# A change to a kernel

A Trainium2 kernel in raw Bass. Each change is traced through the code before it is run; then its result is given, and at the end why.

## The inputs

From the reference program:

~~~python
kernel_name = 'mk_xattn_seq_d1_seqx_r2_80a393'
~~~

The reference program's inputs, by name, type and shape:

~~~text
x: float32 [16, 512, 512]
ctx_1024: float32 [16, 512, 512]
L0_xattn_Wq: float32 [512, 512]
L0_xattn_bq: float32 [512]
L0_xattn_Wk: float32 [512, 512]
L0_xattn_bk: float32 [512]
L0_xattn_Wv: float32 [512, 512]
L0_xattn_bv: float32 [512]
L0_xattn_Wo: float32 [512, 512]
L0_xattn_bo: float32 [512]
L0_xattn_ln1_g: float32 [512]
L0_xattn_ln1_b: float32 [512]
L0_xattn_W1: float32 [512, 2048]
L0_xattn_b1: float32 [2048]
L0_xattn_W2: float32 [2048, 512]
L0_xattn_b2: float32 [512]
L0_xattn_ln2_g: float32 [512]
L0_xattn_ln2_b: float32 [512]
~~~

## The kernel

This version passes the check below. Parts that the changes do not touch are left out, as marked.

~~~python
import numpy as np
import concourse.bass as bass
from concourse import mybir
from contextlib import ExitStack
F32 = mybir.dt.float32
F32R = mybir.dt.float32r
BF16 = mybir.dt.bfloat16
U32 = mybir.dt.uint32
F16 = mybir.dt.float16
ALU = mybir.AluOpType
ACT = mybir.ActivationFunctionType
AX_X = mybir.AxisListType.X
P = 128
HEADS = 16
MASKED = -1e30
LN_EPS = 1e-5
PROB_BITS = 10
NORM_BOUND = 24.0
HALF_TOP = 16384.0
SUM_TOP = 8192.0
BACK = 2
class Item:
    def __init__(self, n):
        self.n, self.parity = n, n % 2
def due(window, slot, slots, items, first, span=1):
    for back in range(BACK + 1):
        k = slot + slots * back - first
        if 0 <= k < span and 0 <= window - back < items:
            yield Item(window - back), k
def after_first(steps):
    return [(item, k) for item, k in steps if item.n]
def wait_for(eng, sem, per, item, c):
    if per * item.n + c > 0:
        eng.wait_ge(sem, per * item.n + c)
def side_by_side(first, second, start, pace):
    at = 0
    for _ in first:
        at += 1
        if at > start and (at - start) % pace == 0:
            next(second)
    for _ in second:
        pass
class Bounds:
    def __init__(self, nc, stack, w1, w2, b1, g1, be1):
        def sb(name, shape, dt=F32):
            return stack.enter_context(nc.sbuf_tensor(name, shape, dt))
        def sem(name):
            return stack.enter_context(nc.semaphore(name))
        self.w1, self.w2 = (w.rearrange("r (c n) -> (r c) n", n=512) for w in (w1, w2))
        self.pairs = w2.shape[0] // (2 * P)
        self.w2_halves = nc.dram_tensor("w2_halves", [P, self.pairs, 2, 7, 256], F16, kind="Internal").ap()
# ... lines 52 to 62 left out
        self.scale = sb("scale", [P, 4])
# ... lines 64 to 68 left out
        self.rows = nc.dram_tensor("scan_rows", [P, 4], F32, kind="Internal").ap()
# ... lines 70 to 76 left out
        self.halves_stored = sem("w2_halves_stored")
# ... lines 78 to 82 left out
    def tiles(self, step):
        w, k = (self.w2, step) if step < self.pairs else (self.w1, step - self.pairs)
        return [w[(2 * k + n) * P:(2 * k + n + 1) * P, :] for n in (1, 0)]
    def mixes(self, raw):
        block = raw[:, :, :].rearrange("p i (h n) -> p (i h) n", n=256)
        half = raw[:, :, :].bitcast(F16).rearrange("p i (h n) -> p (i h) n", n=512)
        return block, ((block[:, 4:7, :], self.mix_hi[:, :, :], half[:, 4:7, 0:256]),
                       (block[:, 0:4, :], half[:, 4:8, 256:512], half[:, 0:4, 0:256]))
    def column(self, step):
        return 1 if step < self.pairs else 0
def attention(nc, stack, xT, cT, weights, biases, ctx_rows, stored, load_first, load_vectors, bounds):
    B, D, S = xT.shape
    KT = D // P
    GROUPS = HEADS // 4
    HD = D // HEADS
    QT = S // P
    VW = 3 * HD + 2
    SLOTS = 12 * GROUPS
    SCALE = float(HD) ** -0.5
    PROB_BIAS = PROB_BITS * float(np.log(2.0))
    assert D == S == 512 and HD == 32 and B % 2 == 0 and B > BACK
    CTX_LOAD = 18
    CTX_SPLIT = 24
    X_LOAD = 28
    X_SPLIT = 37
    LIN = 32
    OUT = LIN + 4
    MAX_AT = LIN + 25
    ROW_AT = MAX_AT + 11
    ST_AT = ROW_AT + 6
    PV_AT = ST_AT + 3
    UNITS = [("v", 0), ("v", 1), ("k", 0), ("q", 0), ("v", 2), ("k", 1), ("q", 1), ("v", 3),
             ("k", 2), ("q", 2), ("k", 3), ("q", 3)]
    KQ_INDEX = {u: n for n, u in enumerate(u for u in UNITS if u[0] != "v")}
    GROUP_READY = {t: OUT + 4 * UNITS.index(("q", t)) + 1 for t in range(GROUPS)}
    FIRST_LOADS = LIN + 4 * UNITS.index(("v", QT - 1)) + 5 - SLOTS
    VECTOR_LOADS = GROUP_READY[GROUPS - 1] - SLOTS + 1
    SCAN_LOAD = 42
    SCAN_LOOK = SLOTS + 2
    MIX = SLOTS - 2
    HALF_HI = (SLOTS + 6, SLOTS + 12)
    HALF_LO = (SLOTS + 7, SLOTS + 13)
    HALF_STORE = (SLOTS + 8, SLOTS + 14)
    SCANS = 2
    MAX_UNITS = [(0, (0, 1, 2, 3)), (1, (0, 1)), (1, (2, 3)), (2, (0,)), (2, (1,)), (2, (2,)), (2, (3,)),
                 (3, (0,)), (3, (1,)), (3, (2,)), (3, (3,))]
    NMAX = len(MAX_UNITS)
    ST_UNITS = [((0, 0),), ((1, 0), (3, 3 * P)), ((2, 0),)]
    ST_WIDTH = [4 * P, 4 * P, 2 * P]
    FIRST = ("v", "c", "k", "q")
    FIRST_SPLITS = {at: [(w, j) for j in range(KT)] for w, at in (("k", LIN + 1), ("q", LIN + 5))}
    FIRST_TURN = [("v", j // 2) if j % 2 == 0 else ("c", j // 2) for j in range(2 * KT)]
    SHARED_MOVES = 2
    NCHUNK = 2 * KT
    CONSTS = 5 + 6 + 3 + 2
    RAW = KT
    PROBS = 4
    def sem(name):
        return stack.enter_context(nc.semaphore(name))
    with ExitStack() as held:
        def sb(name, shape, dt):
            return held.enter_context(nc.sbuf_tensor(name, shape, dt))
        with ExitStack() as place:
            place.enter_context(nc.sbuf_tensor("first_at", [P, 4, KT, S], F32))
            first = place.enter_context(nc.sbuf_tensor("first", [P, len(FIRST), KT, S], F32))
# ... lines 148 to 152 left out
        W = {w: sb(f"w{w}", [P, 2, KT, D], F32R) for w in "vkq"}
        raw = sb("raw", [P, RAW, D], F32)
        V = sb("V", [P, 2, QT, HEADS, VW], BF16)
        vf = sb("vf", [P, D], F32)
        heads = sb("heads", [P, GROUPS, 2, 4, S], F32R)
        maxima = sb("maxima", [P, 2, QT, 4], F32)
# ... lines 159 to 162 left out
        bias = {"k": sb("bk", [P, GROUPS], F32), "q": sb("bq", [P, GROUPS], F32)}
        identb = sb("identb", [P, P], BF16)
        mask_q = sb("mask_q", [P, S], BF16)
        mask_q0 = sb("mask_q0", [P, 4, P], BF16)
        mask_k = sb("mask_k", [P, 2, P], BF16)
        mask_k0 = sb("mask_k0", [P, 1, P], BF16)
        lin_ps = held.enter_context(nc.psum_tensor("lin_ps", [P, 2, 512], F32))
        max_ps = held.enter_context(nc.psum_tensor("max_ps", [P, 2, 512], F32))
        st_ps = held.enter_context(nc.psum_tensor("st_ps", [P, 2, 512], F32))
        o_ps = held.enter_context(nc.psum_tensor("o_ps", [P, 2, 512], F32))
    consts = sem("consts")
# ... lines 174 to 176 left out
    raw_loaded = [sem(f"raw_loaded{i}") for i in range(RAW)]
    hi_done = sem("hi_done")
    lo_done = sem("lo_done")
    lin_step = sem("lin_step")
    kq_hi = sem("kq_hi")
    lin_out = sem("lin_out")
# ... lines 183 to 185 left out
    heads_loaded = [sem(f"heads_loaded{t}") for t in range(GROUPS)]
    max_done = sem("max_done")
    max_passed = sem("max_passed")
    max_read = sem("max_read")
# ... lines 190 to 192 left out
    st_done = sem("st_done")
    exp_done = sem("exp_done")
    pl_done = sem("pl_done")
    pv_done = sem("pv_done")
    o_step = sem("o_step")
    o_out = sem("o_out")
    def chunk_of(kind, j):
        return {"c": 3 * KT, "x": 4 * KT}[kind] + j
    firsts = {"v": W["v"], "c": acts["c"], "k": W["k"], "q": W["q"]}
    def first_tile(kind):
        return FIRST.index(kind)
    def first_split(chunks, split_chunk):
        for kind, j in chunks:
            g = first_tile(kind)
            n = FIRST_TURN.index((kind, j)) if kind in "vc" else g * KT + j
            split_chunk(n, first_loaded[g * KT + j], first[:, g, j, :], firsts[kind][:, :, j, :])
    def heads_moves(t):
        for part in range(3):
            for i in range(4):
                four = stage[32 * i:32 * i + 32, t % 2, :, :, :].rearrange("p a b n -> p (a b) n")
                pick = (four[:, 0:3:2, :], four[:, 1:3, :], four[:, 0:4:3, :])[part]
                yield heads[32 * part:32 * part + 32, t, :, i, :].bitcast(F32), pick.bitcast(F32)
    def sync(sp):
# ... lines 216 to 228 left out
        for src, at in bounds.small_at:
            sp.dma_start(bounds.small[:, at], src).then_inc(bounds.small_loaded, 16)
        def source(a, item, j):
            return a[item.n, j * P:(j + 1) * P, :]
        for window in range(B + BACK):
            for s in range(SLOTS):
                for item, _ in due(window, s, SLOTS, B, SCAN_LOAD):
                    for n, src in enumerate(bounds.tiles(item.n)):
                        wait_for(sp, lo_done, NCHUNK, item, chunk_of("x", n) + 1)
                        sp.dma_start(raw[:, n, :], src).then_inc(raw_loaded[n], 16)
                if (window, s) == (B, SCAN_LOOK - SLOTS + 2):
                    sp.wait_ge(bounds.kept, B)
                    sp.dma_start(bounds.rows, bounds.top[:, :]).then_inc(bounds.spread, 16)
                    sp.wait_ge(bounds.spread, 16)
                    sp.dma_start(raw[:, 0, :], bounds.rows.rearrange("p c -> (p c)").rearrange("(a n) -> a n", a=1)
                                 .to_broadcast([P, 4 * P])).then_inc(bounds.gathered, 16)
                for t in range(GROUPS):
                    for item, _ in due(window, s, SLOTS, B, GROUP_READY[t]):
                        wait_for(sp, lin_out, len(UNITS), item, UNITS.index(("q", t)) + 1)
                        wait_for(sp, st_done, SLOTS, item, 12 * t + 12 - SLOTS)
                        for n, (dst, src) in enumerate(heads_moves(t)):
                            if item.n == 0 and t < SHARED_MOVES and n % 2:
                                continue
                            sp.dma_start(dst, src).then_inc(heads_loaded[t], 16)
                for g, at in enumerate((slice(4, 7), slice(0, 4))):
                    for item, _ in due(window, s, SLOTS, B, HALF_STORE[g]):
                        if item.n >= bounds.pairs:
                            continue
                        _, parts = bounds.mixes(raw)
                        for part, ready in ((0, bounds.half_hi), (1, bounds.half_lo)):
                            wait_for(sp, ready, 2, item, g + 1)
                            sp.dma_start(bounds.w2_halves[:, item.n, part, at, :], parts[g][1 + part]
                                         ).then_inc(bounds.halves_stored, 16)
                if (window, s) == (B, FIRST_LOADS):
                    sp.wait_ge(lin_step, SLOTS * (B - 1) + 4 * UNITS.index(("v", QT - 1)) + 4)
                    for i in range(2):
                        sp.wait_ge(stored[i], 32 * GROUPS // 2)
                    load_first(sp)
                if (window, s) == (B, VECTOR_LOADS):
                    sp.wait_ge(lin_step, SLOTS * B)
                    load_vectors(sp)
                for j in range(KT):
                    for item, _ in after_first(due(window, s, SLOTS, B, CTX_LOAD + j)):
                        src = source(cT, item, j)
                        wait_for(sp, lo_done, NCHUNK, item, chunk_of("x", j) + 1 - NCHUNK)
                        if j < SCANS:
                            wait_for(sp, bounds.seen, SCANS, item, 2)
                        if item.n <= bounds.pairs:
                            wait_for(sp, bounds.halves_stored, 64, item, 0)
                        sp.dma_start(raw[:, j, :], src).then_inc(raw_loaded[j], 16)
                    for item, _ in after_first(due(window, s, SLOTS, B, X_LOAD + 2 * j)):
                        src = source(xT, item, j)
                        wait_for(sp, lo_done, NCHUNK, item, chunk_of("c", j) + 1)
                        sp.dma_start(raw[:, j, :], src).then_inc(raw_loaded[j], 16)
                for t in range(GROUPS):
                    for item, _ in due(window, s, SLOTS, B, PV_AT + 12 * t + 14):
# ... lines 285 to 288 left out
                        wait_for(sp, o_out, HEADS, item, 4 * t + 4)
                        sp.dma_start(dst[1:P, 0, :], src[1:P, 0, :]).then_inc(stored[t % 2], 16)
                        sp.dma_start(dst[:, 1:QT, :], src[:, 1:QT, :]).then_inc(stored[t % 2], 16)
                for t in range(GROUPS):
# ... lines 293 to 300 left out
    def gpsimd(pool):
        zeros = osum[:, 0:2, :].rearrange("p q d -> p (q d)").bitcast(BF16)
        pool.memset(onorm[0:B, 0, :, :, :].rearrange("p q h d -> p (q h d)"), 0.0).then_inc(consts, 1)
        pool.memset(osum[:, 0:2, :], 0.0).then_inc(consts, 1)
        pool.wait_ge(consts, 2)
        pool.memset(heads[96:98, :, 1, :, :].bitcast(F32), 1.0).then_inc(consts, 1)
        pool.wait_ge(consts, 3)
        pool.memset(V[:, :, :, :, 3 * HD:VW], 1.0).then_inc(consts, 1)
        pool.wait_ge(consts, 4)
        pool.affine_select(out=identb[:, :], in_=zeros, compare_op=ALU.not_equal, fill=1.0,
                           base=0, pattern=[[-1, P]], channel_multiplier=1).then_inc(consts, 1)
        pool.memset(mask_q[:, 0:S - P], 0.0).then_inc(consts, 1)
        pool.affine_select(out=mask_q[:, S - P:S], in_=zeros, compare_op=ALU.is_gt, fill=MASKED,
                           base=0, pattern=[[-1, P]], channel_multiplier=1).then_inc(consts, 1)
        for i in range(4):
            pool.affine_select(out=mask_q0[:, i, :], in_=zeros, compare_op=ALU.is_gt, fill=MASKED,
                               base=0, pattern=[[-1, P]], channel_multiplier=1).then_inc(consts, 1)
        for tile, n in ((mask_k, 2), (mask_k0, 1)):
            for i in range(n):
                pool.affine_select(out=tile[:, i, :], in_=zeros, compare_op=ALU.is_gt, fill=MASKED,
                                   base=0, pattern=[[1, P]], channel_multiplier=-1).then_inc(consts, 1)
        pool.wait_ge(consts, CONSTS - 2)
        pool.memset(mask_q0[0:1, :, 0:1], 0.0).then_inc(consts, 1)
        pool.memset(mask_k0[0:1, :, 0:1], 0.0).then_inc(consts, 1)
        for window in range(B + BACK):
            for s in range(SLOTS):
# ... lines 327 to 349 left out
    def scalar(act):
        def split(item, kind, j):
            wait_for(act, raw_loaded[j], 48 if j < SCANS else 32, item, 16 if kind == "x" else 0)
            act.activation(acts[kind][:, 0, j, :], raw[:, j, :], ACT.Copy).then_inc(hi_done, 1)
        def split_first(n, loaded, src, parts):
            act.wait_ge(loaded, 16)
            act.activation(parts[:, 0, :], src, ACT.Copy).then_inc(hi_done, 1)
        first_split(FIRST_TURN, split_first)
        for window in range(B + BACK):
            for s in range(SLOTS):
# ... lines 360 to 382 left out
                for t in range(SHARED_MOVES):
                    if s + SLOTS * window == GROUP_READY[t]:
                        act.wait_ge(lin_out, UNITS.index(("q", t)) + 1)
                        for n, (dst, src) in enumerate(heads_moves(t)):
                            if n % 2:
                                act.dma_start(dst, src).then_inc(heads_loaded[t], 16)
                for j in range(KT):
                    for item, _ in after_first(due(window, s, SLOTS, B, CTX_SPLIT + 2 * j)):
                        wait_for(act, lin_step, SLOTS, item, 4 * UNITS.index(("k", 3)) + j + 1 - SLOTS)
                        split(item, "c", j)
                    for item, _ in due(window, s, SLOTS, B, X_SPLIT + 2 * j):
                        wait_for(act, lin_step, SLOTS, item, 4 * UNITS.index(("q", 3)) + j + 1 - SLOTS)
                        split(item, "x", j)
                for g in range(2):
# ... lines 397 to 419 left out
    def vector(dve):
        def split(item, kind, j):
            wait_for(dve, hi_done, NCHUNK, item, chunk_of(kind, j) + 1)
            dve.tensor_tensor(acts[kind][:, 1, j, :], raw[:, j, :], acts[kind][:, 0, j, :], ALU.subtract
                              ).then_inc(lo_done, 1)
        def split_first(n, loaded, src, parts):
            dve.wait_ge(hi_done, n + 1)
            dve.tensor_tensor(parts[:, 1, :], src, parts[:, 0, :], ALU.subtract).then_inc(lo_done, 1)
        first_split(FIRST_TURN, split_first)
        dve.memset(bounds.top[:, 0:SCANS], 0.0).then_inc(bounds.cleared, 1)
        def scales(dve):
# ... lines 431 to 454 left out
            dve.wait_ge(bounds.step, 12)
            dve.tensor_tensor(evac[:, 0:1], evac[:, 2:3], scale[:, 3:4], ALU.mult).then_inc(bounds.ready, 1)
            dve.tensor_scalar(bounds.less[:, :], evac[:, 3:4], -1.0, None, ALU.mult).then_inc(bounds.ready, 1)
        for window in range(B + BACK):
            for s in range(SLOTS):
                if window == 0:
                    first_split(FIRST_SPLITS.get(s, []), split_first)
                if (window, s) == (0, SLOTS - 1):
                    dve.wait_ge(bounds.small_loaded, 16 * len(bounds.small_at))
                    for column, at in ((2, bounds.b1_part), (3, bounds.norm_part)):
                        dve.tensor_reduce(bounds.top[:, column:column + 1], bounds.small[:, at], AX_X, ALU.max,
                                          apply_absolute_value=True).then_inc(bounds.seen, 1)
                for item, _ in due(window, s, SLOTS, B, SCAN_LOOK):
                    for n in range(SCANS):
                        wait_for(dve, raw_loaded[n], 48, item, 32)
                    wait_for(dve, bounds.kept, 1, item, 0)
                    dve.tensor_reduce(bounds.part[:, :], raw[:, 0:SCANS, :].rearrange("p i n -> p (i n)"), AX_X, ALU.max,
# ... lines 472 to 524 left out
                for t in range(GROUPS):
                    for item, _ in due(window, s, SLOTS, B, ROW_AT + 12 * t):
# ... lines 527 to 532 left out
                        dve.scalar_tensor_tensor(out=lo.bitcast(F32R), in0=by_head, scalar=-1.0, in1=hi,
                                                 op0=ALU.mult, op1=ALU.subtract).then_inc(neg_step, 1)
                        wait_for(dve, neg_step, 2 * GROUPS, item, 2 * t + 2)
                        wait_for(dve, rows_loaded[t % 2], 128, item, 64 * (t // 2))
                        dve.transpose(rows[:, t % 2, :].bitcast(U32),
                                      negmax_parts[:, :, :, :].rearrange("p c h q -> p (c h q)").bitcast(U32)
                                      ).then_inc(rows_ready, 1)
                for j in range(KT):
                    for item, _ in after_first(due(window, s, SLOTS, B, CTX_SPLIT + 2 * j + 2)):
                        split(item, "c", j)
                    for item, _ in due(window, s, SLOTS, B, X_SPLIT + 2 * j + 2):
                        split(item, "x", j)
                for n, (kind, t) in enumerate(UNITS):
                    if kind == "v":
# ... lines 547 to 567 left out
                for t in range(GROUPS):
                    for item, k in due(window, s, SLOTS, B, MAX_AT + 12 * t, 12):
                        if k < NMAX:
                            q, hs = MAX_UNITS[k]
                            n = NMAX * t + k
                            if k == 0:
                                wait_for(dve, rows_ready, GROUPS, item, t - 1)
                            wait_for(dve, max_done, NMAX * GROUPS, item, n + 1)
                            w = P * (q + 1)
                            scores = max_ps[:, (MAX_AT + 12 * t + k) % 2, 0:len(hs) * w]
                            scores = scores.rearrange("p (h n) -> p h n", n=w)
                            if q == 0:
                                dve.tensor_reduce(maxima[:, t % 2, q, :], scores, AX_X, ALU.max
                                                  ).then_inc(max_read, 1)
                                continue
                            dve.sem_inc(max_passed, 1)
                            for a, h in enumerate(hs):
                                last = dve.tensor_tensor_reduce(
                                    out=scores[:, a, :], in0=scores[:, a, :], in1=mask_q[:, S - w:S], scale=1.0,
                                    scalar=MASKED, op0=ALU.add, op1=ALU.max, accum_out=maxima[:, t % 2, q, h:h + 1])
                            last.then_inc(max_read, 1)
                yield
    def tensor(pe):
        def scores_for_max(item, t, k):
# ... lines 592 to 594 left out
            if item.n == 0 and (t, k) == (0, 0):
                pe.wait_ge(consts, CONSTS)
            if k == 0:
                wait_for(pe, heads_loaded[t], 192, item, 192)
            wait_for(pe, max_read, NMAX * GROUPS, item, (n, n - 2)[k] if k < 2 else n - 1)
            w = P * (q + 1)
            if q == 0:
                pe.matmul(max_ps[:, bank, :], identb[:, :], mask_q0[:, :, :], start=True, stop=False,
                          skip_group_check=True)
            for a, i in enumerate(hs):
                last = pe.matmul(max_ps[:, bank, a * w:(a + 1) * w], heads[0:96, t, 0, i, q * P:(q + 1) * P],
                                 heads[0:96, t, 1, i, 0:w], start=(q > 0 and a == 0), stop=(a == len(hs) - 1),
                                 skip_group_check=True)
            last.then_inc(max_done, 1)
        def linear(window, s):
            for n, (kind, t) in enumerate(UNITS):
                a = acts["x" if kind == "q" else "c"]
                for item, j in due(window, s, SLOTS, B, LIN + 4 * n, 4):
                    first = item.n == 0
                    if n == 0 and first:
                        pe.wait_ge(lo_done, FIRST_TURN.index(("c", j)) + 1)
                    elif n in (0, UNITS.index(("q", 0))):
                        wait_for(pe, lo_done, NCHUNK, item, chunk_of("cx"[n > 0], j) + 1)
                    elif first and (kind, t) == ("k", 0) and j == 0:
                        pe.wait_ge(lo_done, 3 * KT)
                    if j == 0:
                        wait_for(pe, lin_out, len(UNITS), item, n - 1)
                    for m, (aw, aa) in enumerate(((0, 0), (0, 1), (1, 0))):
                        if kind == "v":
                            last = pe.matmul(lin_ps[:, n % 2, :], a[:, aw, j, t * P:(t + 1) * P],
                                             W[kind][:, aa, j, :], start=(j == 0 and m == 0),
                                             stop=(j == KT - 1 and m == 2))
                        else:
                            last = pe.matmul(lin_ps[:, n % 2, :], W[kind][:, aw, j, t * P:(t + 1) * P],
                                             a[:, aa, j, :], start=(j == 0 and m == 0),
                                             stop=(j == KT - 1 and m == 2))
                    last.then_inc(lin_step, 1)
        def maximum_scores(window, s):
            for t in range(GROUPS):
                for item, k in due(window, s, SLOTS, B, MAX_AT + 12 * t, 12):
                    if k < NMAX:
                        scores_for_max(item, t, k)
# ... lines 637 to 669 left out
        def masks(window, s, opens):
            for item, k in due(window, s, SLOTS, B, ST_AT, SLOTS):
                unit = ST_UNITS[k % 3]
                tiles = st_ps[:, k % 2, :].rearrange("p (c n) -> p c n", n=P)[:, 0:KT:unit[-1][1] // P or KT, :]
                if opens:
                    wait_for(pe, exp_done, SLOTS, item, k + 1 - 2)
                last = pe.matmul(tiles, identb[:, :], mask_k[:, 0:len(unit), :] if k % 3 else mask_k0[:, :, :],
                                 start=opens, stop=not opens, skip_group_check=True)
                if not opens:
                    last.then_inc(st_done, 1)
        for window in range(B + BACK):
# ... lines 681 to 696 left out
    programs.row_stores = 32 * GROUPS // 2
# ... lines 698 to 700 left out
    programs.heads_read = [(st_done, SLOTS * (B - 1) + 12 * (t + 1)) for t in range(GROUPS)]
    programs.probs_read = (pv_done, SLOTS * B)
    programs.lin_read = (lin_out, len(UNITS) * B)
    programs.max_read = (max_read, NMAX * GROUPS * B)
    programs.st_read = (exp_done, SLOTS * B)
    programs.o_read = (o_out, HEADS * B)
    return programs
class Programs:
    def __init__(self, sync, gpsimd, scalar, vector, tensor):
        self.sync, self.gpsimd, self.scalar, self.vector, self.tensor = sync, gpsimd, scalar, vector, tensor
FRONT_VECTORS = ("bo", "g1", "be1")
BACK_VECTORS = ("b2", "g2", "be2")
class Early:
    def __init__(self, nc, stack, d):
        self.FIRST, self.RAW, self.U = 4, 6, 2
        with ExitStack() as place:
            def sb(name, shape, dt=F32):
                return place.enter_context(nc.sbuf_tensor(name, shape, dt))
# ... lines 719 to 724 left out
        self.stored = [stack.enter_context(nc.semaphore(f"stored{i}")) for i in range(2)]
        self.raw_loaded = [stack.enter_context(nc.semaphore(f"w_loaded{i}")) for i in range(self.RAW)]
        self.o_loaded = [stack.enter_context(nc.semaphore(f"o_loaded{u}")) for u in range(self.U)]
        self.x_loaded = stack.enter_context(nc.semaphore("x_loaded"))
        self.columns_loaded = stack.enter_context(nc.semaphore("columns_loaded"))
        self.front_loaded = stack.enter_context(nc.semaphore("front_loaded"))
        self.back_loaded = stack.enter_context(nc.semaphore("back_loaded"))
    def load_blocks(self, sp, u, rows, loaded):
        for b in range(P // 32):
            src = rows.rearrange("(a t) (j b f) -> b t j a f", t=32, f=32, b=P // 32)[b]
            dst = self.o_in[32 * b:32 * b + 32, u, :].rearrange("t (j a f) -> t j a f", f=32, a=P // 32)
            sp.dma_start(dst, src).then_inc(loaded[u], 16)
    def load_tokens(self, sp, ctx_rows, x):
        for u in range(self.U):
            self.load_blocks(sp, u, ctx_rows[u * P:(u + 1) * P, :], self.o_loaded)
        sp.dma_start(self.x_in[:, :, :], x.rearrange("(u p) n -> p u n", p=P)).then_inc(self.x_loaded, 16)
    def load_first(self, sp, ctx_rows, x, wo, columns):
        T = self.U * P
        for n in range(self.FIRST):
            sp.dma_start(self.raw[:, n, :], wo[n * P:(n + 1) * P, :]).then_inc(self.raw_loaded[n], 16)
        self.load_tokens(sp, ctx_rows[0:T, :], x[0:T, :])
        for tile, src in columns:
            sp.dma_start(tile[:, :], src).then_inc(self.columns_loaded, 16)
    def load_vectors(self, sp, vectors):
        for names, loaded in ((FRONT_VECTORS, self.front_loaded), (BACK_VECTORS, self.back_loaded)):
            for v in names:
                src = vectors[v].rearrange("(a n) -> a n", a=1)
                sp.dma_start(self.vec[v][:, :], src.to_broadcast([P, src.shape[1]])).then_inc(loaded, 16)
def feed(nc, stack, ctx_rows, x, wo, w1, w2, b1c, bvc, early, out, bounds, before):
    N, D = x.shape
    FF = w1.shape[1]
    KT, FT = D // P, FF // P
    U = early.U
    T = U * P
    CHUNKS = N // T
    SLOTS = FT
    assert early.FIRST == KT
    assert D == 512 and FT == 16 and N % T == 0 and CHUNKS % 2 == 0 and CHUNKS > BACK
    LOAD = 0
    ADD_BO = 2
    OTR = 2
    PROJ = 5
    RES = 6
# ... lines 768 to 774 left out
    STORE = RES2 + 9
    W1Q = FF // 512
    RAW = early.RAW
    PAIRS = FT // 2
    PRODUCTS = 7
    HALVES = ((0, 1, 2, 3), (4, 5, 6))
    BLOCK = (0, 3, 1, 2, 4, 5, 6)
    HS = 4
    HF = 3
    W2_LOAD_AT = (7, 7, 13, 19, 22)
    def sem(name):
        return stack.enter_context(nc.semaphore(name))
    raw, o_in, x_in, vec = early.raw, early.o_in, early.x_in, early.vec
    raw_loaded, o_loaded, x_loaded = early.raw_loaded, early.o_loaded, early.x_loaded
    front_loaded, back_loaded = early.front_loaded, early.back_loaded
    x1_rows = nc.dram_tensor("x1_rows", [T, D], F32, kind="Internal").ap()
    with ExitStack() as held:
        def sb(name, shape, dt=F32):
            return held.enter_context(nc.sbuf_tensor(name, shape, dt))
        def skip(name, nbytes):
            sb(name, [P, nbytes], mybir.dt.uint8)
# ... lines 796 to 807 left out
        hs = sb("hs", [P, HS, 2, PRODUCTS, P], F16)
        skip("over_V", 25088 - 12288 + 2048 - 14336)
        hf = sb("hf", [P, HF, PRODUCTS + 2, P])
        W2 = sb("W2", [P, PAIRS, 2, PRODUCTS, 256], F16)
# ... lines 812 to 820 left out
        front = held.enter_context(nc.psum_tensor("front", [P, 2, 512], F32))
        h_ps = held.enter_context(nc.psum_tensor("h_ps", [P, 2, 512], F32))
        acc = held.enter_context(nc.psum_tensor("acc", [P, 4, 512], F32))
    w_hi = sem("w_hi")
    w_lo = sem("w_lo")
    w2_loaded = [sem(f"w2_loaded{p}") for p in range(PAIRS)]
# ... lines 827 to 859 left out
    def w1_chunks(f):
        return KT + 4 * (f // (FT // W1Q)) + KT
    def heads_group(p):
        end = 13824 + 2 * PRODUCTS * 512 * (p + 1)
        return min((end - 1) // 16384, 4)
    W2_LOAD = [W2_LOAD_AT[heads_group(p)] for p in range(PAIRS)]
    def split_slot(n):
        return n if n < KT else PROJ + n - KT
    def raw_slot(n):
        k = n % RAW
        return raw[:, k, :] if k < early.FIRST else more_raw[:, k - early.FIRST, :]
    def part_of(n, part):
        return chunks[n][1][:, part, :]
    def weights_due(window, slot, behind=0):
        if window <= BACK:
            return [n for n in range(len(chunks)) if split_slot(n) + behind == slot + SLOTS * window]
        return []
    LNS = 2 * U + 4
# ... lines 878 to 880 left out
    BV_AT = PROJ - 1
    bv_parts = turned[:, 1, :, :, 0:P]
    def sync(sp):
        def token_rows(a, item):
            return a[item.n * T:(item.n + 1) * T, :]
        for window in range(CHUNKS + BACK):
            for s in range(SLOTS):
# ... lines 888 to 904 left out
                if (window, s) == (0, 0):
                    sp.wait_ge(*before.inputs_read)
                    for n in range(early.FIRST, RAW):
                        sp.dma_start(raw_slot(n), chunks[n][0]).then_inc(raw_loaded[n], 16)
                for p in range(PAIRS):
                    if (window, s) == (W2_LOAD[p] // SLOTS, W2_LOAD[p] % SLOTS):
                        sp.wait_ge(*(before.heads_read + [before.o_read])[heads_group(p)])
                        sp.wait_ge(bounds.halves_stored, 64 * PAIRS)
                        if heads_group(p) == 4:
                            for i in range(2):
                                sp.wait_ge(early.stored[i], before.row_stores * (CHUNKS // 2))
                        sp.dma_start(W2[:, p, :, :, :], bounds.w2_halves[:, p, :, :, :]).then_inc(w2_loaded[p], 16)
                for n in weights_due(window, s, 1):
                    if n + RAW < len(chunks):
                        sp.wait_ge(w_lo, n + 1)
                        sp.dma_start(raw_slot(n), chunks[n + RAW][0]).then_inc(raw_loaded[n % RAW], 16)
                for item, _ in due(window, s, SLOTS, CHUNKS, STORE):
                    dst = token_rows(out, item).rearrange("(u p) n -> p u n", p=P)
                    wait_for(sp, ln_out[1], U, item, U)
                    sp.dma_start(dst, y[:, :, :]).then_inc(y_stored, 16)
                yield
        sp.wait_ge(y_stored, 16 * CHUNKS)
    def gpsimd(pool):
        for window in range(CHUNKS + BACK):
# ... lines 929 to 956 left out
    def scalar(act):
        def root(norm, item):
            wait_for(act, ln_var[norm], 1, item, 1)
            act.activation(sd[:, norm, :], ve[:, norm, :], ACT.Sqrt).then_inc(ln_sd[norm], 1)
        for window in range(CHUNKS + BACK):
            for s in range(SLOTS):
                for kind, at in ((0, OTR), (1, X1_TURN)):
                    for u in range(U):
                        for item, _ in due(window, s, SLOTS, CHUNKS, at + (1 + 2 * u, u)[kind]):
# ... lines 966 to 974 left out
                            else:
                                wait_for(act, ctx_turned, U, item, u + 1)
                                if item.n == 0 and u == 0:
                                    act.wait_ge(*before.outputs_staged)
                                wait_for(act, proj_done, U, item, -U)
                                if item.n == 1:
                                    act.wait_ge(bv_done, 1)
                            act.activation(both[:, 0, :, :], block_turned[:, :, :], ACT.Copy).then_inc(turned_hi, 1)
                if (window, s) == (0, OTR + 1):
                    act.wait_ge(early.columns_loaded, 32)
                    act.activation(bv_parts[:, 0, :, :], bvc[:, :].unsqueeze(2).to_broadcast([P, KT, P]), ACT.Copy
                                   ).then_inc(bv_hi, 1)
                for n in weights_due(window, s):
                    act.wait_ge(raw_loaded[n % RAW], 16 * (n // RAW + 1))
                    if n == 0:
                        act.wait_ge(*before.inputs_read)
                    if n == KT:
                        act.wait_ge(bounds.ready, 2)
                    if n < KT:
                        act.activation(part_of(n, 0), raw_slot(n), ACT.Copy).then_inc(w_hi, 1)
                    else:
                        act.activation(part_of(n, 0), raw_slot(n), ACT.Copy, scale=scale_w1).then_inc(w_hi, 1)
                for item, _ in due(window, s, SLOTS, CHUNKS, NORM1):
                    root(0, item)
# ... lines 999 to 1022 left out
        def statistics(norm, item, u, tile):
            dve.bn_stats(stats[:, norm, u, :], tile).then_inc(ln_step[norm], 1)
        def variance(norm, item, tiles):
            wait_for(dve, ln_step[norm], LNS, item, U)
            dve.tensor_copy(gate[:, norm, :], stats[:, norm, 0, 0:1]).then_inc(ln_step[norm], 1)
            for u in range(U):
                dve.bn_aggr(mv[:, norm, u, :], stats[:, norm, u, :]).then_inc(ln_step[norm], 1)
            wait_for(dve, ln_step[norm], LNS, item, 2 * U + 1)
            dve.tensor_scalar(ve[:, norm, :], mv[:, norm, :, 1], LN_EPS, None, ALU.add).then_inc(ln_var[norm], 1)
            for u, tile in enumerate(tiles):
                dve.scalar_tensor_tensor(out=tile, in0=tile, scalar=mv[:, norm, u, 0:1],
                                         in1=vec[f"g{norm + 1}"][:, :], op0=ALU.subtract, op1=ALU.mult
                                         ).then_inc(ln_scaled[norm], 1)
# ... lines 1036 to 1053 left out
        for window in range(CHUNKS + BACK):
# ... lines 1055 to 1167 left out
        for window in range(CHUNKS + BACK):
# ... lines 1169 to 1224 left out
INPUTS = ["xT", "cT", "x", "Wq", "Wk", "Wv", "Wo", "W1", "W2", "bq", "bk", "bv", "b1",
          "bo", "g1", "be1", "b2", "g2", "be2"]
FEED_AFTER = 38
FEED_PACE = 2
def build(nc, a, out):
    tokens, d = a["x"].shape
    ctx_rows = nc.dram_tensor("ctx_rows", [tokens, d], F32, kind="Internal").ap()
    vectors = {v: a[v] for v in FRONT_VECTORS + BACK_VECTORS}
    with ExitStack() as stack:
        bounds = Bounds(nc, stack, a["W1"], a["W2"], a["b1"], a["g1"], a["be1"])
        b1c = stack.enter_context(nc.sbuf_tensor("b1c", list(a["b1"].shape), F32))
        bvc = stack.enter_context(nc.sbuf_tensor("bvc", list(a["bv"].shape), F32))
        early = Early(nc, stack, d)
# ... lines 1238 to 1244 left out
        def _(sp):
            side_by_side(one.sync(sp), two.sync(sp), one.full_slots + FEED_AFTER, FEED_PACE)
        @block.gpsimd
        def _(pool):
            side_by_side(one.gpsimd(pool), two.gpsimd(pool), one.full_slots + FEED_AFTER, FEED_PACE)
        @block.scalar
        def _(act):
            side_by_side(one.scalar(act), two.scalar(act), one.full_slots + FEED_AFTER, FEED_PACE)
        @block.vector
        def _(dve):
            side_by_side(one.vector(dve), two.vector(dve), one.full_slots + FEED_AFTER, FEED_PACE)
        @block.tensor
        def _(pe):
            side_by_side(one.tensor(pe), two.tensor(pe), one.full_slots + FEED_AFTER, FEED_PACE)
def kernel(**inputs):
    import concourse.bacc as bacc
    from concourse.bass_utils import run_bass_kernel_spmd
    def given(name):
        return np.asarray(inputs[name])
    def columns(v):
        return v.reshape(-1, P).T
# ... lines 1266 to 1275 left out
    for name in INPUTS:
        arrays["in_" + name] = np.ascontiguousarray(layout[name])
        args[name] = nc.dram_tensor("in_" + name, arrays["in_" + name].shape, F32, kind="ExternalInput").ap()
    out = nc.dram_tensor("out", [b * s, d], F32, kind="ExternalOutput").ap()
# ... lines 1280 to 1283 left out
~~~

## The check

Each version is built for the chip and then run in the instruction-level simulator with its race detector on. The run must end, and the outputs must be finite and agree with the reference within bounds. A version can fail by a data race, a semaphore race, a deadlock, NaN or inf, wrong values, a read of memory that it has not written, or a refusal by the build. The simulator fills memory that was never written with NaN and refuses most reads of bytes that still belong to an earlier tile. The race detector takes semaphore waits and drains, with what follows from them, as order. Queue order serves between TensorE's matmuls and transposes, except in the row-tile case below; on another engine it does not order a compute instruction's write after an earlier compute instruction's read, whatever the distance. It also counts as data races, when nothing orders them, two engines on one PSUM bank and 32-partition quadrant, reads included; two matmuls from different row tiles of one tiling mode into one bank and quadrant; and two Pool instructions in which different Q7 cores both read or both write the same 16 partitions, the cores being counted from each operand's start partition. A wait on an engine's compute instruction covers its earlier compute instructions. Most reads of SBUF or PSUM bytes last written under another tensor's name are refused, padding included.

## Change 1, to the kernel above

~~~diff
--- before.py
+++ after.py
@@ -101,10 +101,10 @@
     SCALE = float(HD) ** -0.5
     PROB_BIAS = PROB_BITS * float(np.log(2.0))
     assert D == S == 512 and HD == 32 and B % 2 == 0 and B > BACK
-    CTX_LOAD = 18
+    CTX_LOAD = 14
     CTX_SPLIT = 24
     X_LOAD = 28
-    X_SPLIT = 37
+    X_SPLIT = 33
     LIN = 32
     OUT = LIN + 4
     MAX_AT = LIN + 25
@@ -117,12 +117,12 @@
     GROUP_READY = {t: OUT + 4 * UNITS.index(("q", t)) + 1 for t in range(GROUPS)}
     FIRST_LOADS = LIN + 4 * UNITS.index(("v", QT - 1)) + 5 - SLOTS
     VECTOR_LOADS = GROUP_READY[GROUPS - 1] - SLOTS + 1
-    SCAN_LOAD = 42
-    SCAN_LOOK = SLOTS + 2
-    MIX = SLOTS - 2
-    HALF_HI = (SLOTS + 6, SLOTS + 12)
-    HALF_LO = (SLOTS + 7, SLOTS + 13)
-    HALF_STORE = (SLOTS + 8, SLOTS + 14)
+    SCAN_LOAD = 39
+    SCAN_LOOK = SLOTS - 2
+    MIX = SLOTS - 5
+    HALF_HI = (SLOTS + 2, SLOTS + 9)
+    HALF_LO = (SLOTS + 3, SLOTS + 10)
+    HALF_STORE = (SLOTS + 4, SLOTS + 11)
     SCANS = 2
     MAX_UNITS = [(0, (0, 1, 2, 3)), (1, (0, 1)), (1, (2, 3)), (2, (0,)), (2, (1,)), (2, (2,)), (2, (3,)),
                  (3, (0,)), (3, (1,)), (3, (2,)), (3, (3,))]
@@ -134,7 +134,7 @@
     FIRST_TURN = [("v", j // 2) if j % 2 == 0 else ("c", j // 2) for j in range(2 * KT)]
     SHARED_MOVES = 2
     NCHUNK = 2 * KT
-    CONSTS = 5 + 6 + 3 + 2
+    CONSTS = 5 + 3 + 3 + 2
     RAW = KT
     PROBS = 4
     def sem(name):
@@ -163,7 +163,7 @@
         bias = {"k": sb("bk", [P, GROUPS], F32), "q": sb("bq", [P, GROUPS], F32)}
         identb = sb("identb", [P, P], BF16)
         mask_q = sb("mask_q", [P, S], BF16)
-        mask_q0 = sb("mask_q0", [P, 4, P], BF16)
+        mask_q0 = sb("mask_q0", [P, P], BF16)
         mask_k = sb("mask_k", [P, 2, P], BF16)
         mask_k0 = sb("mask_k0", [P, 1, P], BF16)
         lin_ps = held.enter_context(nc.psum_tensor("lin_ps", [P, 2, 512], F32))
@@ -242,14 +242,6 @@
                     sp.wait_ge(bounds.spread, 16)
                     sp.dma_start(raw[:, 0, :], bounds.rows.rearrange("p c -> (p c)").rearrange("(a n) -> a n", a=1)
                                  .to_broadcast([P, 4 * P])).then_inc(bounds.gathered, 16)
-                for t in range(GROUPS):
-                    for item, _ in due(window, s, SLOTS, B, GROUP_READY[t]):
-                        wait_for(sp, lin_out, len(UNITS), item, UNITS.index(("q", t)) + 1)
-                        wait_for(sp, st_done, SLOTS, item, 12 * t + 12 - SLOTS)
-                        for n, (dst, src) in enumerate(heads_moves(t)):
-                            if item.n == 0 and t < SHARED_MOVES and n % 2:
-                                continue
-                            sp.dma_start(dst, src).then_inc(heads_loaded[t], 16)
                 for g, at in enumerate((slice(4, 7), slice(0, 4))):
                     for item, _ in due(window, s, SLOTS, B, HALF_STORE[g]):
                         if item.n >= bounds.pairs:
@@ -259,6 +251,14 @@
                             wait_for(sp, ready, 2, item, g + 1)
                             sp.dma_start(bounds.w2_halves[:, item.n, part, at, :], parts[g][1 + part]
                                          ).then_inc(bounds.halves_stored, 16)
+                for t in range(GROUPS):
+                    for item, _ in due(window, s, SLOTS, B, GROUP_READY[t]):
+                        wait_for(sp, lin_out, len(UNITS), item, UNITS.index(("q", t)) + 1)
+                        wait_for(sp, st_done, SLOTS, item, 12 * t + 12 - SLOTS)
+                        for n, (dst, src) in enumerate(heads_moves(t)):
+                            if item.n == 0 and t < SHARED_MOVES and n % 2:
+                                continue
+                            sp.dma_start(dst, src).then_inc(heads_loaded[t], 16)
                 if (window, s) == (B, FIRST_LOADS):
                     sp.wait_ge(lin_step, SLOTS * (B - 1) + 4 * UNITS.index(("v", QT - 1)) + 4)
                     for i in range(2):
@@ -312,15 +312,14 @@
         pool.memset(mask_q[:, 0:S - P], 0.0).then_inc(consts, 1)
         pool.affine_select(out=mask_q[:, S - P:S], in_=zeros, compare_op=ALU.is_gt, fill=MASKED,
                            base=0, pattern=[[-1, P]], channel_multiplier=1).then_inc(consts, 1)
-        for i in range(4):
-            pool.affine_select(out=mask_q0[:, i, :], in_=zeros, compare_op=ALU.is_gt, fill=MASKED,
-                               base=0, pattern=[[-1, P]], channel_multiplier=1).then_inc(consts, 1)
+        pool.affine_select(out=mask_q0[:, :], in_=zeros, compare_op=ALU.is_gt, fill=MASKED,
+                           base=0, pattern=[[-1, P]], channel_multiplier=1).then_inc(consts, 1)
         for tile, n in ((mask_k, 2), (mask_k0, 1)):
             for i in range(n):
                 pool.affine_select(out=tile[:, i, :], in_=zeros, compare_op=ALU.is_gt, fill=MASKED,
                                    base=0, pattern=[[1, P]], channel_multiplier=-1).then_inc(consts, 1)
         pool.wait_ge(consts, CONSTS - 2)
-        pool.memset(mask_q0[0:1, :, 0:1], 0.0).then_inc(consts, 1)
+        pool.memset(mask_q0[0:1, 0:1], 0.0).then_inc(consts, 1)
         pool.memset(mask_k0[0:1, :, 0:1], 0.0).then_inc(consts, 1)
         for window in range(B + BACK):
             for s in range(SLOTS):
@@ -576,14 +575,11 @@
                             w = P * (q + 1)
                             scores = max_ps[:, (MAX_AT + 12 * t + k) % 2, 0:len(hs) * w]
                             scores = scores.rearrange("p (h n) -> p h n", n=w)
-                            if q == 0:
-                                dve.tensor_reduce(maxima[:, t % 2, q, :], scores, AX_X, ALU.max
-                                                  ).then_inc(max_read, 1)
-                                continue
+                            mask = mask_q[:, S - w:S] if q else mask_q0[:, :]
                             dve.sem_inc(max_passed, 1)
                             for a, h in enumerate(hs):
                                 last = dve.tensor_tensor_reduce(
-                                    out=scores[:, a, :], in0=scores[:, a, :], in1=mask_q[:, S - w:S], scale=1.0,
+                                    out=scores[:, a, :], in0=scores[:, a, :], in1=mask, scale=1.0,
                                     scalar=MASKED, op0=ALU.add, op1=ALU.max, accum_out=maxima[:, t % 2, q, h:h + 1])
                             last.then_inc(max_read, 1)
                 yield
@@ -598,12 +594,9 @@
                 wait_for(pe, heads_loaded[t], 192, item, 192)
             wait_for(pe, max_read, NMAX * GROUPS, item, (n, n - 2)[k] if k < 2 else n - 1)
             w = P * (q + 1)
-            if q == 0:
-                pe.matmul(max_ps[:, bank, :], identb[:, :], mask_q0[:, :, :], start=True, stop=False,
-                          skip_group_check=True)
             for a, i in enumerate(hs):
                 last = pe.matmul(max_ps[:, bank, a * w:(a + 1) * w], heads[0:96, t, 0, i, q * P:(q + 1) * P],
-                                 heads[0:96, t, 1, i, 0:w], start=(q > 0 and a == 0), stop=(a == len(hs) - 1),
+                                 heads[0:96, t, 1, i, 0:w], start=(a == 0), stop=(a == len(hs) - 1),
                                  skip_group_check=True)
             last.then_inc(max_done, 1)
         def linear(window, s):
@@ -781,7 +774,6 @@
     BLOCK = (0, 3, 1, 2, 4, 5, 6)
     HS = 4
     HF = 3
-    W2_LOAD_AT = (7, 7, 13, 19, 22)
     def sem(name):
         return stack.enter_context(nc.semaphore(name))
     raw, o_in, x_in, vec = early.raw, early.o_in, early.x_in, early.vec
@@ -862,7 +854,7 @@
     def heads_group(p):
         end = 13824 + 2 * PRODUCTS * 512 * (p + 1)
         return min((end - 1) // 16384, 4)
-    W2_LOAD = [W2_LOAD_AT[heads_group(p)] for p in range(PAIRS)]
+    W2_LOAD = (10, 11, 13, 15, 20, 21, 23, 25)
     def split_slot(n):
         return n if n < KT else PROJ + n - KT
     def raw_slot(n):
@@ -906,14 +898,6 @@
                     sp.wait_ge(*before.inputs_read)
                     for n in range(early.FIRST, RAW):
                         sp.dma_start(raw_slot(n), chunks[n][0]).then_inc(raw_loaded[n], 16)
-                for p in range(PAIRS):
-                    if (window, s) == (W2_LOAD[p] // SLOTS, W2_LOAD[p] % SLOTS):
-                        sp.wait_ge(*(before.heads_read + [before.o_read])[heads_group(p)])
-                        sp.wait_ge(bounds.halves_stored, 64 * PAIRS)
-                        if heads_group(p) == 4:
-                            for i in range(2):
-                                sp.wait_ge(early.stored[i], before.row_stores * (CHUNKS // 2))
-                        sp.dma_start(W2[:, p, :, :, :], bounds.w2_halves[:, p, :, :, :]).then_inc(w2_loaded[p], 16)
                 for n in weights_due(window, s, 1):
                     if n + RAW < len(chunks):
                         sp.wait_ge(w_lo, n + 1)
@@ -984,6 +968,14 @@
                     act.wait_ge(early.columns_loaded, 32)
                     act.activation(bv_parts[:, 0, :, :], bvc[:, :].unsqueeze(2).to_broadcast([P, KT, P]), ACT.Copy
                                    ).then_inc(bv_hi, 1)
+                for p in range(PAIRS):
+                    if (window, s) == (W2_LOAD[p] // SLOTS, W2_LOAD[p] % SLOTS):
+                        act.wait_ge(*(before.heads_read + [before.o_read])[heads_group(p)])
+                        act.wait_ge(bounds.halves_stored, 64 * PAIRS)
+                        if heads_group(p) == 4:
+                            for i in range(2):
+                                act.wait_ge(early.stored[i], before.row_stores * (CHUNKS // 2))
+                        act.dma_start(W2[:, p, :, :, :], bounds.w2_halves[:, p, :, :, :]).then_inc(w2_loaded[p], 16)
                 for n in weights_due(window, s):
                     act.wait_ge(raw_loaded[n % RAW], 16 * (n // RAW + 1))
                     if n == 0:
~~~

### Trace

1. The hunks in order.
- Constants: `CTX_LOAD` 18→14, `X_SPLIT` 37→33.
- `SCAN_LOAD` 42→39, `SCAN_LOOK` 50→46, `MIX` 46→43, `HALF_HI` (54,60)→(50,57), `HALF_LO` (55,61)→(51,58), `HALF_STORE` (56,62)→(52,59). These touch `raw`, `bounds.seen`, `bounds.kept`, `halves_stored`.
- `CONSTS` 16→13, and `mask_q0` [P,4,P]→[P,P] (768 bytes less).
- sync: the heads moves now follow the half stores within a slot.
- gpsimd: one `affine_select` for `mask_q0` instead of four, and a 2-D memset.
- vector: q == 0 units use `tensor_tensor_reduce` with `mask_q0`; `max_passed` gains one increment per group.
- tensor: the mask matmul goes; `start=(a == 0)` for every q.
- feed: `W2_LOAD` becomes (10,11,13,15,20,21,23,25), and the W2 loads with their waits move from SP to ACT.

2. `CONSTS`. Increments: four memsets 4, `identb` 5, `mask_q` memset 6 and select 7, `mask_q0` 8, three k masks 11, two last memsets 13. `pool.wait_ge(consts, CONSTS - 2)` is 11, reached by exactly the selects. DVE now reads `mask_q0`. PE does `pe.wait_ge(consts, CONSTS)` at item 0, (0,0), before any `max_done`, and DVE waits `max_done` n+1 before reading. The order follows from those waits.

3. PSUM bits for q == 0. w = 128, hs has four entries, so the columns are 0:128 to 384:512 of one bank. The matmul at a = 0 has start=True and clears the bits of the whole 2 KiB bank in its quadrants, as the Trainium skill's PSUM page states. The other three, without it, find clear bits and overwrite. Nothing opens another group in that bank meanwhile, since `max_read` n-1 gates the next unit there.

4. DVE operands for q == 0. `scores[:, a, :]` is [P,128] in PSUM and `mask_q0[:, :]` is [P,128] BF16 in SBUF: one PSUM input, and a 4-byte write to PSUM. The q > 0 units have the same form. The mask value added per head equals what identity times `mask_q0` added. `maxima` columns 0..3 are all written, and the overwrite is gated by `rows_ready` at k == 0. Values hold.

5. `max_passed` now counts 11 per group instead of 10. Does a wait depend on 10? No printed line waits on it; hidden lines are not guessed at.

6. Raw slots, item n, slots from its window start. x splits: ACT at 33,35,37,39, DVE at 35,37,39,41. The scan load at 39 waits `lo_done` for x chunks 0 and 1 (8n+17, 8n+18), split at 35 and 37. Half stores are at 52 and 59; the next context loads are at 62..65, waiting `halves_stored` 64(n+1), which is 2 groups × 2 parts × 16 per item. `raw_loaded[0]` for item 1: context 48, x 64, scan 80 = 48+32. All of these come earlier in program order than their waiters.

7. Heads moves against half stores. `GROUP_READY` is 49, 61, 73, 81, i.e. slots 1, 13, 25, 33 modulo 48; half stores fall at 4 and 11. They never share a slot, so the reorder alters nothing.

8. W2 loads on ACT. `heads_group(p)`: ends 20992, 28160, 35328, 42496, 49664, 56832, 64000, 71168 give 1,1,2,2,3,3,3,4. Every wait travels with the DMA. If `full_slots` is B·48 (its line is left out), feed slot f follows attention slot 39+2f of window B. Then f = 10 is at 59, and `st_done` group 1 ends at slot 49; f = 13 is at 65 against 61; f = 20 is at 79 against 73; f = 25 is at 89, and the last row stores are issued at 79. ACT does not appear to block ahead of its own exponentials. ACT may issue HWDGE DMAs. The PE waits on `w2_loaded` are left out.

9. The gather on SP: `(B, SCAN_LOOK - SLOTS + 2)` was (B,4) and is now (B,0). That slot still exists, and `bounds.kept` ≥ B comes from DVE's last look at slot 46 of window B-1. The gather can proceed.

10. DVE order around the first look. The small reductions sit at `(window, s) == (0, SLOTS - 1)`, slot 47, and add 2 to `bounds.seen`. The look of item 0 was at slot 50, after them. It is now at slot 46, before them. Does any count assume the old order?

11. SP's context load waits `wait_for(sp, bounds.seen, SCANS, item, 2)`, 2n+2: for item 1 it is 4. That is the 2 of the small reductions plus 2 per looked item, so `seen` has a base of 2 that belongs to the small reductions. This load itself stays satisfiable, since both sets come by slot 47.

12. Inside the look, `tensor_reduce(bounds.part...)` must be followed by a combination into `bounds.top` that increments `kept`. The Trainium skill's Vector page says that the DRAIN does not make a same-engine read-after-write safe, so a wait on the reduction must stand before `part` is read. The `.then_inc` of that reduction and that wait are left out. If the counter is `seen`, whose printed base is 2, the wait in the passing code had to exceed 2n+2, or the small reductions alone would have met it at item 0. For item 0 that is 3 or 4.

13. With the new order, at slot 46 DVE has at most 2 in `seen` from item 0's reduction. The two missing increments stand at slot 47 in the same DVE queue, behind the wait. DVE would stop there; PE then lacks DVE's later `max_read` and SP lacks `kept`. This would be a hang independent of timing. It fails to occur only if the combination waits on another semaphore or stands at slot 47 or later, which printed lines do not settle.

14. Weighing. The masks, PSUM flags, raw recycling and W2 moves close on printed lines as far as those go. The one order truly inverted is the first look against the small reductions, both of which feed a cumulative semaphore with a fixed base. The forecast is that DVE waits for its own later increments in window 0, ahead of any later fault. The left-out consuming wait keeps a pass possible; the riskiest access in that case would be the `mask_q0` read on DVE, closed by `max_done` behind `pe.wait_ge(consts, CONSTS)`.

Verdict before the run: it deadlocks (chance of passing: 34 in 100).

### Result

The version failed with a data race.

~~~text
RaceCondition: Single-core race (core 0)
READ(wq) without proper synchronization with prior op WRITE(wq) which is Activation instruction #19, but this READ is only synchronized with Activation instructions through #18.
Prior Instruction I-6683 : ACT Activation wait:S[first_loaded15]>=16 out=[dt.float32r@wq_set+1536:[[4096, 128], [1, 512]]] in=[dt.float32@first_set+7680:[[8192, 128], [1, 512]], 0, 1, 0] func=ActivationFunctionType.Copy  update:S[hi_done]++1
Current Instruction I-14556 : DVE TensorTensor wait:S[hi_done]>=16 out=[dt.float32r@wq_set+3584:[[4096, 128], [1, 512]]] in=[dt.float32@first_set+7680:[[8192, 128], [1, 512]], dt.float32r@wq_set+1536:[[4096, 128], [1, 512]]] op=AluOpType.subtract  update:S[lo_done]++1
~~~

## Trying a fix

The message names DVE's low split of `wq`, j = 3: it waits `hi_done` >= 16, but ACT's high split of that chunk, after `first_loaded15`, is not covered. The counts assume v and c 1 to 8, k 9 to 12, q 13 to 16, x 17 to 20. With `X_SPLIT` at 33, ACT splits x0 and x1 at slots 33 and 35, before q at 37, so q becomes 15 to 18. DVE's x0 split at 35 waits for 17, which still misses the 18th. Every q split must precede x0 on both engines. Keeping `X_SPLIT` and moving k to `LIN` and q to `LIN + 1` does this; one shared slot would overwrite a dictionary key. A similar inversion is printed at the small reductions: slot 47 now follows the look at 46, whose left-out wait likely counts their two `seen` increments. They go before it.

~~~diff
--- before.py
+++ after.py
@@ -131,5 +131,5 @@
     ST_WIDTH = [4 * P, 4 * P, 2 * P]
     FIRST = ("v", "c", "k", "q")
-    FIRST_SPLITS = {at: [(w, j) for j in range(KT)] for w, at in (("k", LIN + 1), ("q", LIN + 5))}
+    FIRST_SPLITS = {at: [(w, j) for j in range(KT)] for w, at in (("k", LIN), ("q", LIN + 1))}
     FIRST_TURN = [("v", j // 2) if j % 2 == 0 else ("c", j // 2) for j in range(2 * KT)]
     SHARED_MOVES = 2
@@ -459,5 +459,5 @@
                 if window == 0:
                     first_split(FIRST_SPLITS.get(s, []), split_first)
-                if (window, s) == (0, SLOTS - 1):
+                if (window, s) == (0, SCAN_LOOK - 1):
                     dve.wait_ge(bounds.small_loaded, 16 * len(bounds.small_at))
                     for column, at in ((2, bounds.b1_part), (3, bounds.norm_part)):
~~~

ACT likely runs its first splits ahead of the x splits within a slot, so q takes counts 13 to 16 and x 17 to 20 on both engines again. The small reductions at slot 45 restore the order before the look. No count total or space changes. The remaining risk is in left-out lines: a reader of `max_passed`, the moved mixes and halves, and the placement of the scale computation. A pass is more likely than not. Chance of passing: 70 in 100.

The patched version passed the check.

The run confirms the repaired `hi_done` order; the patched version was not run on a chip. The patch cures the fault and keeps `X_SPLIT = 33`. It gives up the later start of the first k and q splits. ACT's turn for the first splits is left out, but the message settles the order that matters: DVE had already waited for `hi_done` >= 17, and the high split of `wq` j = 3 was still not covered, so at least two x splits came before it. "Every q split must precede x0 on both engines" asks too much of DVE: the `hi_done` counts assume that order on ACT, while with the low x0 split ahead of the low q splits the printed `lo_done` waits, 17 and up, still cover what they guard. The small reductions' move rests on a guessed wait and was not tested alone. Restoring `X_SPLIT = 37` would also mend the race, but undoes that line.

## Why change 1 failed

The rule comes from the check and the code: a wait for a count covers only the increments counted, so a fixed number names a chunk only while the production order holds. Before the change `X_SPLIT` was 37, the slot of the q splits, and within a slot DVE, and likely ACT, runs the first splits ahead of the x splits. After it, two x increments stood ahead of q on ACT, so the 16 that had named the last q chunk no longer reached it. A chip is exposed too: if `first_loaded15` is late, DVE subtracts an unwritten high part and PE uses the result (not run).

The trace in hindsight. Step 6 went wrong. Its slots are right, but it took `lo_done` 8n+17 as the count of x0 for every item; at item 0 the low x0 split is now the 13th increment, which the wait for 17 still covers. It listed "x splits: ACT at 33,35,37,39, DVE at 35,37,39,41" and checked only `raw` recycling and `raw_loaded`, closing with "All of these come earlier in program order than their waiters". It never set item 0 against `FIRST_SPLITS`, with q at `LIN + 5`. Step 14 repeated the miss: it called the first look against the small reductions "The one order truly inverted", and its verdict of a deadlock did not name the race that was reported.

Steps 10 to 13 found a real inversion of `bounds.seen`. The hang drawn from it was never run alone: the reported read belongs to slot 37, before slot 46, so the message neither confirms nor refutes it. The patched version lacks the inversion, because the small reductions stand at `SCAN_LOOK - 1`, ahead of the first look.

To carry over. When a slot constant moves work that increments a semaphore whose counts name fixed chunks, list the increments in queue order for item 0, with its one-time chunks, and compare each wait's count, together with the higher counts that the same engine has already waited for, with the chunk it is meant to cover.
